# A change to a kernel

A Trainium2 kernel in raw Bass. Each change is traced through the code before it is run; then its result is given, and at the end why.

## The inputs

From the reference program:

~~~python
kernel_name = 'mk_vit_tower_cls_d2_tok_img512_r4_8ba7a3'
~~~

The reference program's inputs, by name, type and shape:

~~~text
x: float32 [64, 3, 224, 224]
cls_tok: float32 [1, 1, 128]
L0_tok_conv_w: float32 [128, 3, 16, 16]
L0_tok_conv_b: float32 [128]
L0_tok_cls_token: float32 [1, 1, 128]
L0_tok_pos_emb: float32 [1, 197, 128]
L0_tok_ln_f: float32 [128]
L0_tok_ln1_0: float32 [128]
L0_tok_qkv_0: float32 [384, 128]
L0_tok_wo_0: float32 [128, 128]
L0_tok_ln2_0: float32 [128]
L0_tok_gate_0: float32 [344, 128]
L0_tok_up_0: float32 [344, 128]
L0_tok_down_0: float32 [128, 344]
L0_tok_ln1_1: float32 [128]
L0_tok_qkv_1: float32 [384, 128]
L0_tok_wo_1: float32 [128, 128]
L0_tok_ln2_1: float32 [128]
L0_tok_gate_1: float32 [344, 128]
L0_tok_up_1: float32 [344, 128]
L0_tok_down_1: float32 [128, 344]
L0_attn_k_w1: float32 [128, 128]
L0_attn_k_b1: float32 [128]
L0_attn_k_w2: float32 [128, 64]
L0_attn_k_b2: float32 [64]
L0_attn_q_w1: float32 [128, 128]
L0_attn_q_b1: float32 [128]
L0_attn_q_w2: float32 [128, 64]
L0_attn_q_b2: float32 [64]
L0_attn_v_w: float32 [128, 128]
L0_attn_v_b: float32 [128]
L0_attn_ln_g: float32 [128]
L0_attn_ln_b: float32 [128]
L0_attn_o_w: float32 [128, 128]
L0_attn_o_b: float32 [128]
L0_ffn_Wr: float32 [128, 8]
L0_ffn_br: float32 [8]
L0_ffn_W1: float32 [8, 128, 512]
L0_ffn_b1: float32 [8, 512]
L0_ffn_W2: float32 [8, 512, 128]
L0_ffn_b2: float32 [8, 128]
L1_attn_tW: float32 [2, 128, 128]
L1_attn_tb: float32 [2, 128]
L1_attn_cW: float32 [2, 128, 128]
L1_attn_cb: float32 [2, 128]
L1_attn_aW: float32 [384]
L1_attn_ab: float32 [1]
L1_attn_frW: float32 [256, 128]
L1_attn_frb: float32 [128]
L1_attn_ffW: float32 [256, 128]
L1_attn_ffb: float32 [128]
L1_ffn_gate_w: float32 [4, 128]
L1_ffn_thr_w: float32 [1, 128]
L1_ffn_fc1_w: float32 [4, 128, 128]
L1_ffn_lora_A: float32 [4, 128, 16]
L1_ffn_lora_B: float32 [4, 16, 128]
L1_ffn_fc2_w: float32 [4, 128, 128]
~~~

## The kernel

This version passes the check below. Parts that the changes do not touch are left out, as marked.

~~~python
import concourse.bass as bass
from concourse import mybir
from contextlib import ExitStack
import numpy as np
P = 128
D = 128
HEADS, DH = 8, 16
PATCH, SIDE = 16, 14
NPATCH = SIDE * SIDE
T = NPATCH + 1
L = T + 1
IMGS = 2
STREAMS = 2
KP = 3 * PATCH * PATCH // P
DFF = 344
FCH = [(0, 128), (128, 128), (256, 88)]
NE, HID = 8, 512
NJ = HID // P
E2, R2 = 4, 16
KD = 64
TC = [(0, 128), (128, T - 128)]
LC = [(0, 128), (128, L - 128)]
TK = 99
NTK = IMGS * L // TK
# ... lines 25 to 35 stand in the diff
         ("conv_b", 1), ("cls_token", 1), ("cls_tok", 1), ("ln_f", 1), ("ln1_0", 1), ("ln1_1", 1),
# ... lines 37 to 44 stand in the diff
        at[name] = (o, n)
        o += n
    return at, o
# ... lines 48 to 54 stand in the diff
    ctx = ExitStack()
    with ctx:
        def sb(name, shape, dt=f32):
            return ctx.enter_context(nc.sbuf_tensor(name, shape, dt))
        W = sb("W", [P, WTOT])
        C = sb("C", [P, CTOT])
        def w(name, a=0, b=None, rows=P):
            o, n = WAT[name]
            return W[0:rows, o + a:o + (n if b is None else b)]
# ... lines 64 to 71 stand in the diff
        G = sb("G", [E2 * R2, D])
        def per_stream(name, shape, dt=f32):
            return [sb(f"{name}{x}", shape, dt) for x in range(STREAMS)]
        img = per_stream("img", [P, KP, IMGS * NPATCH])
        X = per_stream("X", [P, IMGS, L])
# ... lines 77 to 104 stand in the diff
        kqs = [v[0:KD] for v in view(regA, 4 * N, "s n", s=2, n=N)]
        zn = view(regA, 6 * N, "one n", one=1, n=N)
# ... lines 107 to 114 left out
        tS = view(regB, 0, "one n", one=1, n=N)
        cS = view(regB, N, "one n", one=1, n=N)
        dS = view(regB, 2 * N, "one n", one=1, n=N)
        xTS = view(regB, 3 * N, "i c d", i=IMGS, c=2, d=D)
# ... lines 119 to 129 stand in the diff
        gs = per_stream("gs", [TK, 8, NTK])
        outS = per_stream("outS", [P, N])
        ps = [[ctx.enter_context(nc.psum_tensor(f"ps{x}", [P, 4, 512], f32))] for x in range(STREAMS)]
        def bank(x, b, n=N, rows=P, a=0, row0=0):
            return ps[x][0][row0:row0 + rows, b, a:a + n]
        def banks(x, b, n, rows=P, a=0):
            return ps[x][0][0:rows, b:b + 2, a:a + n]
        class Signal:
            def __init__(self, name, times=1, by=1, blocks=False, split=False):
                self.sems = [ctx.enter_context(nc.semaphore(f"{name}{x if split else ''}"))
                             for x in range(STREAMS if split else 1)]
                self.times, self.by, self.blocks = times, by, blocks
            def of(self, x):
                return self.sems[x % len(self.sems)]
            def done(self, it, x, k=0):
                if len(self.sems) > 1:
                    return it * (self.times * self.by) + (k + 1) * self.by
                at = x * self.times + k if self.blocks else k * STREAMS + x
                return it * (self.times * STREAMS * self.by) + (at + 1) * self.by
        loaded = ctx.enter_context(nc.semaphore("weights_loaded"))
        setup_d = ctx.enter_context(nc.semaphore("setup_vector"))
        setup_p = ctx.enter_context(nc.semaphore("setup_tensor"))
        stored = ctx.enter_context(nc.semaphore("stored"))
# ... lines 153 to 155 left out
        sq_ready = Signal("sq_ready", 5)
        ms_mm = Signal("ms_mm", 5)
# ... lines 158 to 166 stand in the diff
        max_ready = Signal("max_ready", 2 * 8)
        score_mm = Signal("score_mm", 2 * 8)
# ... lines 169 to 174 left out
        gu_mm = Signal("gu_mm", 2 * 3)
# ... lines 176 to 181 left out
        z_ready = Signal("z_ready", 5)
        H_ready = Signal("H_ready", 3)
# ... lines 184 to 201 left out
        oh_ready = Signal("oh_ready")
        ohT_mm = Signal("ohT_mm")
        ohT_ready = Signal("ohT_ready")
        mk_mm = Signal("mk_mm", NE)
        mk_ready = Signal("mk_ready", NE)
        xe_ready = Signal("xe_ready", NE)
        hid_mm = Signal("hid_mm", NJ, blocks=True)
        hid_ready = Signal("hid_ready", NJ, blocks=True)
        y_mm = Signal("y_mm", NE + 1, blocks=True)
        ysel_ready = Signal("ysel_ready", NE, blocks=True)
# ... lines 212 to 234 left out
        wr_ready = Signal("wr_ready")
        lo_mm = Signal("lo_mm")
# ... lines 237 to 246 stand in the diff
        def _(sp):
# ... lines 248 to 253 stand in the diff
                sp.wait_ge(out_ready.of(x), out_ready.done(it, x))
                sp.dma_start(out[it, x], outS[x][:, :]).then_inc(stored, 16)
            for x in XS:
                load(0, x)
            with sp.Fori(0, iters - 1) as it:
                for x in XS:
                    sp.wait_ge(img_used.of(x), img_used.done(it, x))
# ... lines 261 to 263 left out
            for x in XS:
                store(iters - 1, x)
            sp.wait_ge(stored, 16 * STREAMS * iters)
# ... lines 267 to 272 stand in the diff
                for x in XS:
                    Xf = X[x][:].rearrange("p i t -> p (i t)")
                    for e in range(NE):
                        pool.wait_ge(ysel_ready.of(x), ysel_ready.done(it, x, e))
                        if e:
                            pool.wait_ge(Hy_ready.of(x), Hy_ready.done(it, x, e - 1))
                        nc.gpsimd.tensor_tensor(Xf, Xf, ysel[x][:, e], ALU.add).then_inc(Hy_ready.of(x), 1)
        @block.scalar
        def _(act):
# ... lines 282 to 303 left out
                    rsqrt_of(it, x, k, bank(x, 1), 1e-5)
            with act.Fori(0, iters) as it:
# ... lines 306 to 315 stand in the diff
                            for cc, (_, m) in enumerate(TC):
                                last = nc.scalar.activation(pt[x][0:m, cc].rearrange("p a t -> p (a t)"),
                                                            bank(x, cc, 2 * T, rows=m), ACT.Exp)
                            last.then_inc(exp_ready.of(x), 1)
                    for x in XS:
                        act.wait_ge(pv_mm.of(x), pv_mm.done(it, x, l))
                        nc.scalar.copy(oS[x], banks(x, 2, IMGS * T)).then_inc(o_ready.of(x), 1)
# ... lines 323 to 353 left out
                for x in XS:
                    act.wait_ge(r_mm.of(x), r_mm.done(it, x))
                    nc.scalar.copy(rS[x], bank(x, 0)).then_inc(r_ready.of(x), 1)
# ... lines 357 to 365 stand in the diff
                        nc.scalar.copy(mk[x][:, e], bank(x, 2 + e % 2)).then_inc(mk_ready.of(x), 1)
# ... lines 367 to 373 stand in the diff
                        act.wait_ge(tc_mm.of(x), tc_mm.done(it, x, i))
                        if i:
# ... lines 376 to 407 left out
                for x in XS:
                    act.wait_ge(gd_ready.of(x), gd_ready.done(it, x))
                    nc.scalar.activation(gl[x][:, 1], gl[x][:, 0], ACT.Exp).then_inc(ge_ready.of(x), 1)
                    for e in range(E2):
                        act.wait_ge(h2_mm.of(x), h2_mm.done(it, x, e))
                        nc.scalar.activation(hid[x][:, e], bank(x, e % 2), ACT.Relu).then_inc(h2_ready.of(x), 1)
                for x in XS:
                    act.wait_ge(wr_mm.of(x), wr_mm.done(it, x))
                    nc.scalar.copy(wr[x], bank(x, 2, rows=E2 * R2)).then_inc(wr_ready.of(x), 1)
        @block.vector
        def _(dve):
            dve.wait_ge(loaded, LOADS)
            V = nc.vector
            V.tensor_copy(identb[:], c("ident"))
# ... lines 422 to 436 stand in the diff
            with dve.Fori(0, iters) as it:
                seen = [0] * STREAMS
                def then(x, ins):
                    ins.then_inc(own.of(x), 1)
                    dve.wait_ge(own.of(x), own.done(it, x, seen[x]))
                    seen[x] += 1
# ... lines 443 to 449 stand in the diff
                    dve.wait_ge(sig.of(x), sig.done(it, x, k))
                    V.tensor_tensor(X[x][:, :, at:L], X[x][:, :, at:L],
                                    bank(x, b, IMGS * (L - at)).rearrange("p (i t) -> p i t", i=IMGS),
                                    ALU.add).then_inc(r[0].of(x), 1)
                def scale_z(o, k, dst):
                    for x in XS:
                        dve.wait_ge(rs_ready.of(x), rs_ready.done(it, x, k))
                        V.tensor_tensor(dst[x][:].rearrange("p i t -> p (i t)") if dst is z else dst[x][:],
                                        bank(x, 0), rs[x][:, 0], ALU.mult).then_inc(z_ready.of(x), 1)
                for x in XS:
# ... lines 460 to 462 left out
                    V.tensor_copy(X[x][:, :, 1:2], w("pos", 0, 1).unsqueeze(1).broadcast_to([P, IMGS, 1])).then_inc(x_ready.of(x), 1)
                for l in range(2):
                    scale_h(2 * l, 3 * l)
                    for x in XS:
                        dve.wait_ge(v_mm.of(x), v_mm.done(it, x, l))
                        for cc, (_, m) in enumerate(TC):
                            src = bank(x, 3, 512, rows=m).rearrange("p (i c h d) -> p i c h d", i=IMGS, c=2, h=HEADS)
# ... lines 470 to 479 stand in the diff
                            for cc, (_, m) in enumerate(TC):
                                last = V.tensor_reduce(nm[x][0:m, i, cc, 2 * hp:2 * hp + 2],
# ... lines 482 to 487 stand in the diff
                    for x in XS:
                        add_x(x, 2, wo_mm, l, (x_ready,))
                    scale_h(2 * l + 1, 3 * l + 2)
                    for j, (_, m) in enumerate(FCH):
                        for x in XS:
                            dve.wait_ge(sil_ready.of(x), sil_ready.done(it, x, 3 * l + j))
                            V.tensor_tensor(ff[x][0:m, j], sil[x][0:m, j], bank(x, (2 * j + 1) % 4, IMGS * T, rows=m),
                                            ALU.mult).then_inc(ff_ready.of(x), 1)
# ... lines 496 to 504 left out
                for x in XS:
                    dve.wait_ge(v0_mm.of(x), v0_mm.done(it, x))
                    for cc, (_, m) in enumerate(LC):
                        src = bank(x, 0, 512, rows=m).rearrange("p (i c d) -> p i c d", i=IMGS, c=2)
# ... lines 509 to 529 left out
                for x in XS:
                    dve.wait_ge(ao_mm.of(x), ao_mm.done(it, x))
                    dve.wait_ge(Hz_ready.of(x), Hz_ready.done(it, x))
                    Xf = X[x][:].rearrange("p i t -> p (i t)")
                    V.scalar_tensor_tensor(Xf, bank(x, 2), obp[:], Xf, ALU.add, ALU.add).then_inc(H_ready.of(x), 1)
                scale_z(2, 10, z)
                for x in XS:
                    dve.wait_ge(rt_mm.of(x), rt_mm.done(it, x))
                    g = lg[x]
                    def flat(k):
                        return g[:, k].rearrange("p c e -> p (c e)")
                    def spread(k):
                        return lgs[x][:, k].unsqueeze(2).broadcast_to([TK, NTK, NE])
                    then(x, V.tensor_tensor(flat(0), bank(x, 2, NTK * NE, rows=TK), w("br", rows=TK), ALU.add))
                    then(x, V.tensor_reduce(lgs[x][:, 0], g[:, 0], AX.X, ALU.max))
# ... lines 545 to 565 stand in the diff
                        src = (z[x][:] if i == 0 else xh[x][:, 0]).rearrange("p i t -> p (i t)")
# ... lines 567 to 569 left out
                        V.tensor_tensor(xh[x][:, i].rearrange("p i t -> p (i t)"), dS[x], src, ALU.add).then_inc(xh_ready.of(x), 1)
                for x in XS:
                    dve.wait_ge(xh_ready.of(x), xh_ready.done(it, x, 1))
                    V.tensor_scalar(xw[x], xh[x][:, 1], w("aw", 2, 3), w("aw", 1, 2), ALU.mult, ALU.add).then_inc(xw_ready.of(x), 1)
# ... lines 574 to 599 left out
                for x in XS:
# ... lines 601 to 618 left out
                    V.tensor_tensor(wrep[x][:], g[:, 3, :, 0:E2].unsqueeze(3).broadcast_to([TK, NTK, E2, R2]),
                                    s[:, 7].unsqueeze(2).unsqueeze(3).broadcast_to([TK, NTK, E2, R2]),
                                    ALU.mult).then_inc(wv_ready.of(x), 1)
                for x in XS:
                    dve.wait_ge(wr_ready.of(x), wr_ready.done(it, x))
                    dve.wait_ge(lo_mm.of(x), lo_mm.done(it, x))
                    V.tensor_tensor(low[x], wr[x], bank(x, 3, rows=E2 * R2), ALU.mult).then_inc(low_ready.of(x), 1)
                for x in XS:
                    dve.wait_ge(ro_mm.of(x), ro_mm.done(it, x))
                    V.tensor_tensor(outS[x][:], X[x][:].rearrange("p i t -> p (i t)"), bank(x, 0), ALU.add).then_inc(out_ready.of(x), 1)
                dve.wait_ge(out_ready.of(STREAMS - 1), out_ready.done(it, STREAMS - 1))
                dve.wait_ge(stored, it * (16 * STREAMS) + 16 * STREAMS)
                assert seen == [CHAIN] * STREAMS, seen
        @block.tensor
        def _(pe):
            mm = nc.tensor.matmul
            def flat(t):
                return t.rearrange("p i t -> p (i t)")
            pe.wait_ge(setup_d, 1)
# ... lines 638 to 643 left out
            with pe.Fori(0, iters) as it:
                def wait(x, sig, k=0):
                    pe.wait_ge(sig.of(x), sig.done(it, x, k))
                def unit(x, b, lhsT, rhs, sig=None, rows=P, n=N):
                    r = mm(bank(x, b, n, rows=rows), lhsT, rhs, start=True, stop=True)
                    if sig is not None:
                        r.then_inc(sig.of(x), 1)
# ... lines 651 to 667 left out
                for l in range(2):
# ... lines 669 to 707 stand in the diff
                        wait(x, exp_ready, 8 * l + s)
                        for a in range(2):
                            hd = 2 * hp + a
# ... lines 711 to 734 left out
                    for j, (f0, m) in enumerate(FCH):
                        for x in XS:
                            if j == 0:
                                wait(x, h_ready, 2 * l + 1)
# ... lines 739 to 746 stand in the diff
                            last = mm(bank(x, 2, IMGS * T), w(f"down{l}", D * j, D * j + D, rows=m), ff[x][0:m, j],
# ... lines 748 to 751 left out
                for x in XS:
                    wait(x, z_ready, 0)
# ... lines 754 to 788 left out
                for x in XS:
                    wait(x, z_ready, 2)
# ... lines 791 to 793 left out
                    last.then_inc(rt_mm.of(x), 1)
# ... lines 795 to 801 stand in the diff
                        if e == 0:
# ... lines 803 to 818 stand in the diff
                        if e >= 4:
                            wait(x, ysel_ready, e - 4)
                        for j in range(NJ):
# ... lines 822 to 831 stand in the diff
                        wait(x, z_ready if i == 0 else xh_ready, 3 if i == 0 else 0)
                        src = flat(z[x][:]) if i == 0 else flat(xh[x][:, 0])
# ... lines 834 to 839 left out
                            last = nc.tensor.transpose(bank(x, 2, D, rows=m, a=(2 * i + cc) * D), xh[x][:, 1, i, t0:t0 + m], c("ident"))
# ... lines 841 to 894 left out
def arrange(inp):
    b = inp["x"].shape[0]
    iters = b // (IMGS * STREAMS)
    pt = np.asarray(inp["x"]).reshape(iters, STREAMS, IMGS, 3, SIDE, PATCH, SIDE, PATCH)
    pt = pt.transpose(0, 1, 3, 5, 7, 2, 4, 6).reshape(iters, STREAMS, KP, P, IMGS * NPATCH)
    pt = np.ascontiguousarray(pt.transpose(0, 1, 3, 2, 4)).reshape(iters, STREAMS, P, KP, IMGS * NPATCH)
    a = {}
    def put(name, m):
        m = np.asarray(m)
        full = np.zeros((P, m.shape[1]), m.dtype)
        full[:m.shape[0]] = m
        a[name] = full
    def col(name, v):
        put(name, np.asarray(v).reshape(-1, 1))
# ... lines 909 to 915 stand in the diff
        put(f"gate{l}", g[f"L0_tok_gate_{l}"].T)
# ... lines 917 to 924 left out
    for n in ("k_b1", "q_b1", "k_b2", "q_b2", "ln_g", "ln_b", "o_b"):
# ... lines 926 to 936 stand in the diff
        put(n, g[f"L1_attn_{n}"].reshape(2, D, D).transpose(1, 0, 2).reshape(D, 2 * D))
# ... lines 938 to 958 left out
    weights = np.concatenate([a[n] for n, _ in WSPEC], axis=1)
    assert weights.shape == (P, WTOT)
    k = {}
    k["ident"] = np.eye(P)
# ... lines 963 to 969 stand in the diff
    k["sel"] = sel
    t = np.arange(L)
    full = (t[:, None] <= t[None, :]) / np.sqrt((t[None, :] + 1.0) * (KD // 2))
    causal = np.zeros((P, L + LC[1][1]))
# ... lines 974 to 976 left out
    k["iota"] = np.broadcast_to(np.tile(np.arange(NE) - NE, NTK), (P, NTK * NE))
    es = np.zeros((P, NE, P))
# ... lines 979 to 993 stand in the diff
    r = run_bass_kernel_spmd(nc, [arrays], core_ids=[0])
    got = r.results[0]["out"].reshape(iters, STREAMS, P, IMGS, L)
    return np.ascontiguousarray(got.transpose(0, 1, 3, 4, 2).reshape(iters * STREAMS * IMGS, L, D))
~~~

## The check

Each version is built for the chip and then run in the instruction-level simulator with its race detector on. The run must end, and the outputs must be finite and agree with the reference within bounds. A version can fail by a data race, a semaphore race, a deadlock, NaN or inf, wrong values, a read of memory that it has not written, or a refusal by the build. The simulator fills memory that was never written with NaN and refuses most reads of bytes that still belong to an earlier tile. The race detector takes semaphore waits and drains, with what follows from them, as order. Queue order serves between TensorE's matmuls and transposes, except in the row-tile case below; on another engine it does not order a compute instruction's write after an earlier compute instruction's read, whatever the distance. It also counts as data races, when nothing orders them, two engines on one PSUM bank and 32-partition quadrant, reads included; two matmuls from different row tiles of one tiling mode into one bank and quadrant; and two Pool instructions in which different Q7 cores both read or both write the same 16 partitions, the cores being counted from each operand's start partition. A wait on an engine's compute instruction covers its earlier compute instructions. Most reads of SBUF or PSUM bytes last written under another tensor's name are refused, padding included.

## Change 1, to the kernel above

~~~diff
--- before.py
+++ after.py
@@ -25,11 +25,14 @@
 N = IMGS * L
 BLK = 32
 TINY = 2.0 ** 20
-WSPEC = [("conv", KP * D), ("qkv0", 3 * D), ("qkv1", 3 * D), ("wo0", 2 * D), ("wo1", 2 * D),
+GH = HEADS // 2
+HR = GH * DH
+SC = 64.0
+WSPEC = [("conv", KP * D), ("qkv0", 5 * D), ("qkv1", 5 * D), ("wo0", 2 * D), ("wo1", 2 * D),
          ("gate0", DFF), ("gate1", DFF), ("up0", DFF), ("up1", DFF),
          ("down0", 3 * D), ("down1", 3 * D),
          ("k_w1", D), ("q_w1", D), ("k_w2", KD), ("q_w2", KD), ("v_w", D), ("o_w", D), ("v_b", D),
-         ("Wr", NE), ("W1", NE * HID), ("W2", NE * NJ * D),
+         ("Wr", NE),
          ("tW", 2 * D), ("cW", 2 * D), ("frW", 2 * D), ("ffW", 2 * D),
          ("gt", E2 + 1), ("fc1", E2 * D), ("lA", E2 * E2 * R2), ("lB", E2 * E2 * R2), ("fc2", E2 * D),
          ("pos", T), ("br", NTK * NE), ("b1", HID), ("b2", D),
@@ -37,8 +40,8 @@
          ("ln2_0", 1), ("ln2_1", 1), ("k_b1", 1), ("q_b1", 1), ("k_b2", 1), ("q_b2", 1),
          ("ln_g", 1), ("ln_b", 1), ("o_b", 1), ("tb", 2), ("cb", 2), ("aw", 3), ("ab", 1),
          ("frb", 1), ("ffb", 1)]
-CSPEC = [("ident", P), ("centre", D), ("mean", D), ("ones", D), ("hmask", HEADS), ("sel", P),
-         ("causal", L + LC[1][1]), ("iota", NTK * NE), ("expsel", NE * P), ("one", L)]
+CSPEC = [("ident", P), ("centre", D), ("mean", D), ("ones", D), ("hmask", 4), ("smask", 4), ("lowrows", 2), ("sel", P),
+         ("causal", L + LC[1][1]), ("iota", NTK * NE), ("expsel", NE * P)]
 def offsets(spec):
     at, o = {}, 0
     for name, n in spec:
@@ -48,7 +51,8 @@
 WAT, WTOT = offsets(WSPEC)
 CAT, CTOT = offsets(CSPEC)
 PIECE = 2048
-def build(nc, iters, patches, weights, consts, out):
+assert NE * HID == 2 * PIECE == NE * NJ * D
+def build(nc, iters, patches, weights, experts, consts, out):
     f32, bf16, i32 = mybir.dt.float32, mybir.dt.bfloat16, mybir.dt.int32
     ALU, ACT, AX = mybir.AluOpType, mybir.ActivationFunctionType, mybir.AxisListType
     LNEXP = "natural_log_exp_and_others"
@@ -64,8 +68,13 @@
         def c(name, a=0, b=None, rows=P):
             o, n = CAT[name]
             return C[0:rows, o + a:o + (n if b is None else b)]
-        identb = sb("identb", [P, P], bf16)
-        expselb = sb("expselb", [NE, NE, P], bf16)
+        f16 = mybir.dt.float16
+        identb = sb("identb", [P, P], f16)
+        expselb = sb("expselb", [NE, NE, P], f16)
+        W1s = sb("W1s", [P, 2, NE * HID], f16)
+        W2s = sb("W2s", [P, 2, NE * NJ * D], f16)
+        b1s = sb("b1s", [2 * NE, HID], f16)
+        b2s = sb("b2s", [2 * NE, D], f16)
         w1row = sb("w1row", [P, L])
         owg = sb("owg", [P, D])
         obp = sb("obp", [P, 1])
@@ -77,28 +86,36 @@
         sq = per_stream("sq", [P, N])
         lnv = per_stream("lnv", [P, 2, N])
         rs = per_stream("rs", [P, 2, N])
-        h = per_stream("h", [P, IMGS, T])
         z = per_stream("z", [P, IMGS, L])
-        kS = per_stream("kS", [P, IMGS, T])
+        h = [t[:].rearrange("p i t -> p (i t)")[:, 0:IMGS * T].rearrange("p (i t) -> p i t", i=IMGS) for t in z]
+        ql = per_stream("ql", [HR + GH, 2, IMGS, T], f16)
+        k1 = per_stream("k1", [P, 2, IMGS, T], f16)
+        k2 = per_stream("k2", [HR + GH, 2, IMGS, T], f16)
         regA = per_stream("regA", [P, NE * N])
         regB = per_stream("regB", [P, NE * N])
         regC = per_stream("regC", [P, NJ * N])
-        def view(reg, at, pattern, **dims):
+        def view(reg, at, pattern, half=False, **dims):
             n = int(np.prod(list(dims.values())))
+            if half:
+                reg, at = [r[:, :].bitcast(f16) for r in reg], 2 * at
             if "one" in dims:
                 return [r[:, at:at + n] for r in reg]
             return [r[:, at:at + n].rearrange(f"p ({pattern}) -> p {pattern}", **dims) for r in reg]
         IT = IMGS * T
-        qm = view(regA, 0, "h i t", h=HEADS, i=IMGS, t=T)
-        xe = view(regA, 0, "e n", e=NE, n=N)
+        qmh = view(regA, 0, "h i t", half=True, h=HEADS, i=IMGS, t=T)
+        qml = view(regA, HEADS * IT // 2, "h i t", half=True, h=HEADS, i=IMGS, t=T)
+        xe = view(regA, 0, "e s n", half=True, e=NE, s=2, n=N)
         sil = view(regB, 0, "j n", j=3, n=IT)
         ff = view(regB, 3 * IT, "j n", j=3, n=IT)
         on = view(regB, 6 * IT, "g n", g=2, n=IT)
-        mk = view(regB, 0, "e n", e=NE, n=N)
+        mk = view(regB, 0, "e n", half=True, e=NE, n=N)
+        zs = view(regB, NE * N // 2, "s n", half=True, s=2, n=N)
         pt = view(regC, 0, "c a t", c=2, a=2, t=T)
+        qh = view(regC, 2 * IT, "g i t", half=True, g=2, i=IMGS, t=T)
+        kt = view(regC, 3 * IT, "g i t", half=True, g=2, i=IMGS, t=T)
         oS = view(regC, 2 * IT, "g n", g=2, n=IT)
-        qS = view(regC, 2 * IT, "i t", i=IMGS, t=T)
         hid = view(regC, 0, "j n", j=NJ, n=N)
+        hs = view(regC, 0, "j s n", half=True, j=NJ, s=2, n=N)
         ysel = view(regA, 0, "e n", e=NE, n=N)
         gel = view(regA, 0, "s n", s=2, n=N)
         kq = [v[0:KD] for v in view(regA, 2 * N, "s i t", s=2, i=IMGS, t=L)]
@@ -119,11 +136,12 @@
         wr = [v[0:E2 * R2] for v in view(regB, 5 * N, "one n", one=1, n=N)]
         low = [v[0:E2 * R2] for v in view(regB, 6 * N, "one n", one=1, n=N)]
         va = per_stream("va", [P, IMGS, 2, HEADS, BLK])
-        nm = per_stream("nm", [P, IMGS, 2, HEADS], bf16)
-        lg = per_stream("lg", [TK, 6, NTK, NE])
+        nm = per_stream("nm", [P, IMGS, 2, HEADS], f16)
+        lg = per_stream("lg", [TK, 4, NTK, NE])
+        oh = per_stream("oh", [TK, NTK, 2, NE], f16)
         lgs = per_stream("lgs", [TK, 2, NTK])
-        ohT = per_stream("ohT", [NE, N])
-        ohTb = per_stream("ohTb", [NE, N], bf16)
+        ohT = per_stream("ohT", [2 * NE, N], f16)
+        ohTs = per_stream("ohTs", [2 * NE, N], f16)
         am = per_stream("am", [P, 3, IMGS, 2])
         gl = per_stream("gl", [TK, 4, NTK, E2 + 1])
         wrep = per_stream("wrep", [TK, NTK, E2, R2])
@@ -158,9 +176,17 @@
         ln_done = Signal("ln_done", 5 + 2 + 5 + 1)
         rs_ready = Signal("rs_ready", 5 + 2 + 5 + 1)
         h_ready = Signal("h_ready", 4)
-        qk_mm = Signal("qk_mm", 2)
+        qk_mm = Signal("qk_mm", 2 * 4)
         v_mm = Signal("v_mm", 2)
-        qk_ready = Signal("qk_ready", 2)
+        qk_ready = Signal("qk_ready", 2 * 4)
+        k1_ready = Signal("k1_ready", 2)
+        k2_ready = Signal("k2_ready", 2)
+        nmT_mm = Signal("nmT_mm", 2)
+        nmT_ready = Signal("nmT_ready", 2)
+        qml_ready = Signal("qml_ready", 2)
+        stage_loaded = ctx.enter_context(nc.semaphore("experts_loaded"))
+        zh_ready = Signal("zh_ready")
+        hh_ready = Signal("hh_ready", NJ, blocks=True)
         v_ready = Signal("v_ready", 2)
         qm_ready = Signal("qm_ready", 2)
         max_mm = Signal("max_mm", 2 * 8)
@@ -237,10 +263,12 @@
         low_ready = Signal("low_ready")
         ro_mm = Signal("ro_mm")
         out_ready = Signal("out_ready")
-        CHAIN = 22
+        CHAIN = 23
         own = Signal("vector_own", CHAIN, split=True)
         LOADS = 16 * (-(-WTOT // PIECE) - (-CTOT // PIECE))
         XS = range(STREAMS)
+        STAGES = [regA[0], regB[0], regA[1], regB[1]]
+        EXPERT_PIECES = [(STAGES[k], experts[k // 2, :, (k % 2) * PIECE:(k % 2 + 1) * PIECE]) for k in range(4)]
         STEPS = [(i, hp) for i in range(IMGS) for hp in range(HEADS // 2)]
         block = ctx.enter_context(nc.Block())
         @block.sync
@@ -248,6 +276,8 @@
             for dst, src, n in ((W, weights, WTOT), (C, consts, CTOT)):
                 for a in range(0, n, PIECE):
                     sp.dma_start(dst[:, a:min(a + PIECE, n)], src[:, a:min(a + PIECE, n)]).then_inc(loaded, 16)
+            for k, (reg, src) in enumerate(EXPERT_PIECES):
+                sp.dma_start(reg[:, 0:PIECE], src).then_inc(stage_loaded, 16)
             def load(it, x):
                 sp.dma_start(img[x][:, :, :], patches[it, x]).then_inc(img_loaded.of(x), 16)
             def store(it, x):
@@ -267,6 +297,10 @@
         @block.gpsimd
         def _(pool):
             with pool.Fori(0, iters) as it:
+                for l in range(2):
+                    for x in XS:
+                        pool.wait_ge(qk_ready.of(x), qk_ready.done(it, x, 4 * l + 3))
+                        nc.gpsimd.tensor_copy(k2[x][0:HR], kt[x][0:HR]).then_inc(k2_ready.of(x), 1)
                 for x in XS:
                     pool.wait_ge(z_ready.of(x), z_ready.done(it, x, 0))
                     nc.gpsimd.tensor_tensor(X[x][:], X[x][:], z[x][:], ALU.add).then_inc(Hz_ready.of(x), 1)
@@ -306,10 +340,14 @@
                 nc.scalar.preload_act_table_set(LNEXP)
                 for l in range(2):
                     rms(it, 2 * l, 3 * l)
-                    for x in XS:
-                        act.wait_ge(qk_mm.of(x), qk_mm.done(it, x, l))
-                        nc.scalar.copy(qS[x].rearrange("p i t -> p (i t)"), bank(x, 1, IMGS * T))
-                        nc.scalar.copy(kS[x][:].rearrange("p i t -> p (i t)"), bank(x, 2, IMGS * T)).then_inc(qk_ready.of(x), 1)
+                    for k, (dst, g, b) in enumerate(((qh, 0, 1), (qh, 1, 2), (kt, 0, 3), (kt, 1, 0))):
+                        for x in XS:
+                            act.wait_ge(qk_mm.of(x), qk_mm.done(it, x, 4 * l + k))
+                            nc.scalar.copy(dst[x][:, g].rearrange("p i t -> p (i t)"), bank(x, b, IT)).then_inc(qk_ready.of(x), 1)
+                    for x in XS:
+                        act.wait_ge(nmT_mm.of(x), nmT_mm.done(it, x, l))
+                        nc.scalar.copy(ql[x][HR:HR + GH].rearrange("p g i t -> p g (i t)"),
+                                       ps[x][0][HR:HR + GH, 0:2, 0:IT]).then_inc(nmT_ready.of(x), 1)
                     for s in range(len(STEPS)):
                         for x in XS:
                             act.wait_ge(score_mm.of(x), score_mm.done(it, x, 8 * l + s))
@@ -357,9 +395,12 @@
                 layernorm(it, 1, 9)
                 layernorm(it, 2, 10)
                 for x in XS:
+                    act.wait_ge(z_ready.of(x), z_ready.done(it, x, 2))
+                    nc.scalar.copy(zs[x][:, 0], z[x][:].rearrange("p i t -> p (i t)")).then_inc(zh_ready.of(x), 1)
+                for x in XS:
                     act.wait_ge(ohT_mm.of(x), ohT_mm.done(it, x))
-                    nc.scalar.copy(ohT[x][:], bank(x, 3, rows=NE))
-                    nc.scalar.copy(ohTb[x][:], bank(x, 3, rows=NE)).then_inc(ohT_ready.of(x), 1)
+                    nc.scalar.copy(ohT[x][:], bank(x, 3, rows=2 * NE))
+                    nc.scalar.mul(ohTs[x][:], bank(x, 3, rows=2 * NE), SC).then_inc(ohT_ready.of(x), 1)
                 for e in range(NE):
                     for x in XS:
                         act.wait_ge(mk_mm.of(x), mk_mm.done(it, x, e))
@@ -367,7 +408,7 @@
                 for x in XS:
                     for j in range(NJ):
                         act.wait_ge(hid_mm.of(x), hid_mm.done(it, x, j))
-                        nc.scalar.activation(hid[x][:, j], bank(x, j), ACT.Relu).then_inc(hid_ready.of(x), 1)
+                        nc.scalar.activation(hs[x][:, j, 0], bank(x, j), ACT.Relu).then_inc(hh_ready.of(x), 1)
                 layernorm(it, 3, 11)
                 for i in range(2):
                     for x in XS:
@@ -422,15 +463,32 @@
             V.tensor_copy(expselb[:].rearrange("p e n -> p (e n)"), c("expsel", rows=NE))
             for x in XS:
                 V.memset(va[x][:], 1.0)
-            V.tensor_scalar(w1row[:], c("one"), w("aw", 0, 1), None, ALU.mult)
+                V.memset(k2[x][HR:], 1.0)
+            V.tensor_scalar(w1row[:], c("ones", 0, 1).broadcast_to([P, L]), w("aw", 0, 1), None, ALU.mult)
             V.tensor_scalar(owg[:], w("o_w"), w("ln_g"), None, ALU.mult)
             for l in range(2):
-                V.tensor_scalar(w(f"qkv{l}", 0, D), w(f"qkv{l}", 0, D), w(f"ln1_{l}"), DH ** -0.5, ALU.mult, ALU.mult)
-                V.tensor_scalar(w(f"qkv{l}", D), w(f"qkv{l}", D), w(f"ln1_{l}"), None, ALU.mult)
+                V.tensor_scalar(w(f"qkv{l}", 0, 2 * D), w(f"qkv{l}", 0, 2 * D), w(f"ln1_{l}"), DH ** -0.5, ALU.mult, ALU.mult)
+                V.tensor_scalar(w(f"qkv{l}", 2 * D), w(f"qkv{l}", 2 * D), w(f"ln1_{l}"), None, ALU.mult)
                 V.tensor_scalar(w(f"gate{l}"), w(f"gate{l}"), w(f"ln2_{l}"), None, ALU.mult)
                 V.tensor_scalar(w(f"up{l}"), w(f"up{l}"), w(f"ln2_{l}"), None, ALU.mult)
             V.tensor_scalar(w("pos", 1), w("pos", 1), w("conv_b"), None, ALU.add)
-            V.tensor_scalar(w("pos", 0, 1), w("pos", 0, 1), w("cls_token"), None, ALU.add).then_inc(setup_d, 1)
+            V.tensor_scalar(w("pos", 0, 1), w("pos", 0, 1), w("cls_token"), None, ALU.add)
+            for k, (reg, _) in enumerate(EXPERT_PIECES):
+                dst, a = (W1s, W2s)[k // 2], (k % 2) * PIECE
+                dve.wait_ge(stage_loaded, 16 * len(EXPERT_PIECES))
+                V.tensor_scalar(dst[:, 0, a:a + PIECE], reg[:, 0:PIECE], SC, None, ALU.mult)
+            V.tensor_scalar(b1s[:], w("b1", rows=2 * NE), SC, None, ALU.mult)
+            V.tensor_scalar(b2s[:], w("b2", rows=2 * NE), SC, None, ALU.mult)
+            for name in ("b1", "b2"):
+                last = V.tensor_scalar(w(name, rows=2 * NE), w(name, rows=2 * NE), SC, None, ALU.mult)
+            last.then_inc(setup_d, 1)
+            dve.wait_ge(setup_d, 1)
+            for k, (reg, _) in enumerate(EXPERT_PIECES):
+                dst, a = (W1s, W2s)[k // 2], (k % 2) * PIECE
+                V.scalar_tensor_tensor(dst[:, 1, a:a + PIECE], reg[:, 0:PIECE], SC, dst[:, 0, a:a + PIECE],
+                                       ALU.mult, ALU.subtract)
+            V.scalar_tensor_tensor(b1s[:], b1s[:], c("lowrows", 1, 2, rows=2 * NE), w("b1", rows=2 * NE), ALU.mult, ALU.add)
+            V.scalar_tensor_tensor(b2s[:], b2s[:], c("lowrows", 1, 2, rows=2 * NE), w("b2", rows=2 * NE), ALU.mult, ALU.add)
             dve.wait_ge(setup_p, 1)
             V.tensor_scalar(obp[:], bank(0, 0, 1), w("o_b"), None, ALU.add)
             V.tensor_copy(G[:], bank(0, 1, D, rows=E2 * R2)).then_inc(setup_d, 1)
@@ -443,7 +501,7 @@
                 def scale_h(o, k):
                     for x in XS:
                         dve.wait_ge(rs_ready.of(x), rs_ready.done(it, x, k))
-                        V.tensor_tensor(h[x][:], X[x][:, :, 1:L],
+                        V.tensor_tensor(h[x], X[x][:, :, 1:L],
                                         rs[x][:, 0, 0:IMGS * T].rearrange("p (i t) -> p i t", i=IMGS),
                                         ALU.mult).then_inc(h_ready.of(x), 1)
                 def add_x(x, b, sig, k, r, at=1):
@@ -470,10 +528,22 @@
                             for i in range(IMGS):
                                 last = V.tensor_copy(va[x][0:m, i, cc, :, 0:DH], src[:, i, cc])
                         last.then_inc(v_ready.of(x), 1)
-                        dve.wait_ge(qk_ready.of(x), qk_ready.done(it, x, l))
-                        for hd in range(HEADS):
-                            last = V.tensor_scalar(qm[x][:, hd], qS[x], c("hmask", hd, hd + 1), None, ALU.mult)
-                        last.then_inc(qm_ready.of(x), 1)
+                    for g in range(2):
+                        for x in XS:
+                            dve.wait_ge(qk_ready.of(x), qk_ready.done(it, x, 4 * l + g))
+                            qlg, qhg = (t[x][0:HR, g].rearrange("p i t -> p (i t)") for t in (ql, qh))
+                            V.tensor_tensor(qlg, bank(x, 1 + g, IT, rows=HR), qhg, ALU.subtract)
+                            for a in range(GH):
+                                last = V.tensor_scalar(qmh[x][:, GH * g + a], qh[x][:, g], c("hmask", a, a + 1), None, ALU.mult)
+                            if g:
+                                last.then_inc(qm_ready.of(x), 1)
+                    for g in range(2):
+                        for x in XS:
+                            dve.wait_ge(qk_ready.of(x), qk_ready.done(it, x, 4 * l + 2 + g))
+                            k1g, ktg = (t[x][:, g].rearrange("p i t -> p (i t)") for t in (k1, kt))
+                            last = V.scalar_tensor_tensor(k1g, ktg, c("lowrows", 0, 1), bank(x, 3 - 3 * g, IT), ALU.mult, ALU.add)
+                            if g:
+                                last.then_inc(k1_ready.of(x), 1)
                     for s, (i, hp) in enumerate(STEPS):
                         for x in XS:
                             dve.wait_ge(max_mm.of(x), max_mm.done(it, x, 8 * l + s))
@@ -482,6 +552,12 @@
                                                        bank(x, 2 * (s % 2) + cc, 2 * T, rows=m).rearrange("p (a t) -> p a t", a=2),
                                                        AX.X, ALU.max, negate=True)
                             last.then_inc(max_ready.of(x), 1)
+                    for x in XS:
+                        dve.wait_ge(nmT_ready.of(x), nmT_ready.done(it, x, l))
+                        for hd in range(HEADS):
+                            last = V.tensor_scalar(qml[x][0:HR + GH, hd], ql[x][:, hd // GH],
+                                                   c("smask", hd % GH, hd % GH + 1, rows=HR + GH), None, ALU.mult)
+                        last.then_inc(qml_ready.of(x), 1)
                     for x in XS:
                         dve.wait_ge(rs_ready.of(x), rs_ready.done(it, x, 3 * l + 1))
                         V.tensor_tensor(on[x], oS[x], rs[x][:, :, 0:IMGS * T], ALU.mult).then_inc(on_ready.of(x), 1)
@@ -545,21 +621,30 @@
                     then(x, V.tensor_tensor(g[:, 1], g[:, 0], spread(0), ALU.is_ge))
                     then(x, V.tensor_tensor(flat(2), flat(1), c("iota", rows=TK), ALU.mult))
                     then(x, V.tensor_reduce(lgs[x][:, 1], g[:, 2], AX.X, ALU.min))
-                    V.tensor_tensor(g[:, 3], c("iota", rows=TK).rearrange("p (c e) -> p c e", e=NE),
-                                    spread(1), ALU.is_equal).then_inc(oh_ready.of(x), 1)
+                    for s in range(2):
+                        last = V.tensor_tensor(oh[x][:, :, s], c("iota", rows=TK).rearrange("p (c e) -> p c e", e=NE),
+                                               spread(1), ALU.is_equal)
+                    last.then_inc(oh_ready.of(x), 1)
+                for x in XS:
+                    dve.wait_ge(zh_ready.of(x), zh_ready.done(it, x))
+                    then(x, V.tensor_tensor(zs[x][:, 1], z[x][:].rearrange("p i t -> p (i t)"), zs[x][:, 0], ALU.subtract))
                 for e in range(NE):
                     for x in XS:
                         dve.wait_ge(mk_ready.of(x), mk_ready.done(it, x, e))
-                        V.tensor_tensor(xe[x][:, e], z[x][:].rearrange("p i t -> p (i t)"), mk[x][:, e], ALU.mult).then_inc(xe_ready.of(x), 1)
+                        V.tensor_tensor(xe[x][:, e], zs[x], mk[x][:, e].unsqueeze(1).broadcast_to([P, 2, N]), ALU.mult).then_inc(xe_ready.of(x), 1)
+                for x in XS:
+                    for j in range(NJ):
+                        dve.wait_ge(hh_ready.of(x), hh_ready.done(it, x, j))
+                        V.scalar_tensor_tensor(hs[x][:, j, 1], bank(x, j), 0.0, hs[x][:, j, 0], ALU.max, ALU.subtract).then_inc(hid_ready.of(x), 1)
                 for x in XS:
                     for e in range(NE):
                         dve.wait_ge(y_mm.of(x), y_mm.done(it, x, e))
-                        V.tensor_tensor(ysel[x][:, e], bank(x, e % 4), mk[x][:, e], ALU.mult).then_inc(ysel_ready.of(x), 1)
+                        V.scalar_tensor_tensor(ysel[x][:, e], bank(x, e % 4), SC ** -2, mk[x][:, e], ALU.mult, ALU.mult).then_inc(ysel_ready.of(x), 1)
                 for x in XS:
                     Xf = X[x][:].rearrange("p i t -> p (i t)")
                     dve.wait_ge(y_mm.of(x), y_mm.done(it, x, NE))
                     dve.wait_ge(Hy_ready.of(x), Hy_ready.done(it, x, NE - 1))
-                    V.tensor_tensor(Xf, Xf, bank(x, 0), ALU.add).then_inc(H_ready.of(x), 1)
+                    V.scalar_tensor_tensor(Xf, bank(x, 0), SC ** -2, Xf, ALU.mult, ALU.add).then_inc(H_ready.of(x), 1)
                 scale_z(3, 11, z)
                 for i in range(2):
                     for x in XS:
@@ -669,39 +754,46 @@
                     mean_square(2 * l)
                     for x in XS:
                         wait(x, h_ready, 2 * l)
-                        unit(x, 1, w(f"qkv{l}", 0, D), flat(h[x][:]), n=IMGS * T)
-                        unit(x, 2, w(f"qkv{l}", D, 2 * D), flat(h[x][:]), qk_mm, n=IMGS * T)
                         for i in range(IMGS):
                             for cc, (t0, m) in enumerate(TC):
-                                last = mm(bank(x, 3, D, rows=m, a=(2 * i + cc) * D), h[x][:, i, t0:t0 + m],
-                                          w(f"qkv{l}", 2 * D), start=True, stop=True)
+                                last = mm(bank(x, 0, D, rows=m, a=(2 * i + cc) * D), h[x][:, i, t0:t0 + m],
+                                          w(f"qkv{l}", 4 * D), start=True, stop=True)
                         last.then_inc(v_mm.of(x), 1)
+                    for k, b in enumerate((1, 2, 3, 0)):
+                        for x in XS:
+                            if k == 3:
+                                wait(x, v_ready, l)
+                            unit(x, b, w(f"qkv{l}", D * k, D * k + D), flat(h[x]), qk_mm, n=IT)
                     for s, (i, hp) in enumerate(STEPS):
                         for x in XS:
                             if s == 0:
                                 wait(x, qm_ready, l)
-                            elif s == 1:
-                                wait(x, v_ready, l)
-                            else:
+                                wait(x, k1_ready, l)
+                            elif s >= 2:
                                 wait(x, max_ready, 8 * l + s - 2)
                             for cc, (t0, m) in enumerate(TC):
                                 for a in range(2):
-                                    q = qm[x][:, 2 * hp + a, i, t0:t0 + m].bitcast(bf16)[:, 1::2]
-                                    k = kS[x][:, i].bitcast(bf16)[:, 1::2]
-                                    last = mm(bank(x, 2 * (s % 2) + cc, T, rows=m, a=a * T), q, k, start=True, stop=True)
+                                    last = mm(bank(x, 2 * (s % 2) + cc, T, rows=m, a=a * T),
+                                              qmh[x][:, 2 * hp + a, i, t0:t0 + m], k1[x][:, hp // 2, i], start=True, stop=True)
                             last.then_inc(max_mm.of(x), 1)
+                    for x in XS:
+                        wait(x, max_ready, 8 * l + 7)
+                        for g in range(2):
+                            for i in range(IMGS):
+                                for tc, (t0, m) in enumerate(TC):
+                                    last = mm(bank(x, g, m, rows=GH, a=i * T + t0, row0=HR), nm[x][0:m, i, tc, GH * g:GH * g + GH],
+                                              identb[0:m, 0:m], start=True, stop=True, tile_position=(0, HR))
+                        last.then_inc(nmT_mm.of(x), 1)
                     def scores(x, s):
                         i, hp = STEPS[s]
                         if s == 0:
-                            wait(x, max_ready, 8 * l + 7)
+                            wait(x, qml_ready, l)
+                            wait(x, k2_ready, l)
                         for cc, (s0, ms) in enumerate(TC):
-                            mm(bank(x, cc, 2 * T, rows=ms), kS[x][:, i, s0:s0 + ms], qm[x][:, 2 * hp:2 * hp + 2, i],
+                            mm(bank(x, cc, 2 * T, rows=ms), k1[x][:, hp // 2, i, s0:s0 + ms], qmh[x][:, 2 * hp:2 * hp + 2, i],
                                start=True, stop=False)
-                            for a in range(2):
-                                for tc, (t0, mt) in enumerate(TC):
-                                    last = mm(bank(x, cc, mt, rows=ms, a=a * T + t0),
-                                              nm[x][0:mt, i, tc, 2 * hp + a:2 * hp + a + 1].broadcast_to([mt, ms]),
-                                              identb[0:mt, 0:mt], start=False, stop=(a == 1 and tc == 1))
+                            last = mm(bank(x, cc, 2 * T, rows=ms), k2[x][:, hp // 2, i, s0:s0 + ms],
+                                      qml[x][0:HR + GH, 2 * hp:2 * hp + 2, i], start=False, stop=True)
                         last.then_inc(score_mm.of(x), 1)
                     def values(x, s):
                         i, hp = STEPS[s]
@@ -739,8 +831,8 @@
                             if j == 2:
                                 wait(x, ff_ready, 3 * l)
                             b = (2 * j) % 4
-                            unit(x, b, w(f"gate{l}", f0, f0 + m), flat(h[x][:]), None, m, IMGS * T)
-                            unit(x, b + 1, w(f"up{l}", f0, f0 + m), flat(h[x][:]), gu_mm, m, IMGS * T)
+                            unit(x, b, w(f"gate{l}", f0, f0 + m), flat(h[x]), None, m, IMGS * T)
+                            unit(x, b + 1, w(f"up{l}", f0, f0 + m), flat(h[x]), gu_mm, m, IMGS * T)
                     for x in XS:
                         wait(x, ff_ready, 3 * l + 2)
                         for j, (_, m) in enumerate(FCH):
@@ -795,7 +887,8 @@
                 for x in XS:
                     wait(x, oh_ready)
                     for k in range(NTK):
-                        last = mm(bank(x, 3, TK, rows=NE, a=TK * k), lg[x][:, 3, k], c("ident", 0, TK, rows=TK), start=True, stop=True)
+                        last = mm(bank(x, 3, TK, rows=2 * NE, a=TK * k), oh[x][:, k].rearrange("p s e -> p (s e)"),
+                                  identb[0:TK, 0:TK], start=True, stop=True)
                     last.then_inc(ohT_mm.of(x), 1)
                 for e in range(NE):
                     for x in XS:
@@ -803,16 +896,18 @@
                             wait(x, ohT_ready)
                         if e >= 2:
                             wait(x, mk_ready, e - 2)
-                        unit(x, 2 + e % 2, expselb[:, e], ohTb[x][:], mk_mm)
+                        unit(x, 2 + e % 2, expselb[:, e], ohT[x][0:NE], mk_mm)
                 for x in XS:
                     wait(x, mk_ready, NE - 1)
                     for j in range(NJ):
-                        mm(bank(x, j), w("b1", P * j, P * j + P, rows=NE), ohT[x][:], start=True, stop=False)
+                        mm(bank(x, j), b1s[:, P * j:P * j + P], ohT[x][:], start=True, stop=False)
                         for e in range(NE):
                             if j == 0:
                                 wait(x, xe_ready, e)
-                            last = mm(bank(x, j), w("W1", HID * e + P * j, HID * e + P * j + P), xe[x][:, e],
-                                      start=False, stop=(e == NE - 1))
+                            o = HID * e + P * j
+                            for ws, zp in ((0, 0), (0, 1), (1, 0)):
+                                last = mm(bank(x, j), W1s[:, ws, o:o + P], xe[x][:, e, zp],
+                                          start=False, stop=(e == NE - 1 and ws == 1))
                         last.then_inc(hid_mm.of(x), 1)
                 for x in XS:
                     for e in range(NE):
@@ -822,10 +917,12 @@
                             if e == 0:
                                 wait(x, hid_ready, j)
                             o = (e * NJ + j) * D
-                            last = mm(bank(x, e % 4), w("W2", o, o + D), hid[x][:, j], start=(j == 0), stop=(j == NJ - 1))
+                            for ws, hp in ((0, 0), (0, 1), (1, 0)):
+                                last = mm(bank(x, e % 4), W2s[:, ws, o:o + D], hs[x][:, j, hp],
+                                          start=(j == 0 and ws == 0 and hp == 0), stop=(j == NJ - 1 and ws == 1))
                         last.then_inc(y_mm.of(x), 1)
                     wait(x, ysel_ready, 4)
-                    unit(x, 0, w("b2", rows=NE), ohT[x][:], y_mm)
+                    unit(x, 0, b2s[:], ohTs[x][:], y_mm)
                 layernorm(3, lambda x: flat(X[x][:]), H_ready, 1)
                 for i in range(2):
                     for x in XS:
@@ -909,7 +1006,8 @@
     g = {k: np.asarray(v) for k, v in inp.items()}
     put("conv", g["L0_tok_conv_w"].reshape(D, KP, P).transpose(2, 1, 0).reshape(P, KP * D))
     for l in range(2):
-        put(f"qkv{l}", g[f"L0_tok_qkv_{l}"].T)
+        qkv = g[f"L0_tok_qkv_{l}"].T
+        put(f"qkv{l}", np.concatenate([qkv[:, HR * k:HR * k + HR] for k in range(4) for _ in range(2)] + [qkv[:, 2 * D:]], axis=1))
         wo = np.zeros((2, 4, BLK, D), g[f"L0_tok_wo_{l}"].dtype)
         wo[:, :, 0:DH] = g[f"L0_tok_wo_{l}"].T.reshape(2, 4, DH, D)
         put(f"wo{l}", wo.reshape(2, P, D).transpose(1, 0, 2).reshape(P, 2 * D))
@@ -926,11 +1024,11 @@
         col(n, g[f"L0_attn_{n}"])
     put("v_b", np.broadcast_to(g["L0_attn_v_b"], (P, D)))
     put("Wr", g["L0_ffn_Wr"])
-    put("W1", g["L0_ffn_W1"].transpose(1, 0, 2).reshape(D, NE * HID))
-    put("W2", g["L0_ffn_W2"].reshape(NE, NJ, P, D).transpose(2, 0, 1, 3).reshape(P, NE * NJ * D))
+    experts = np.stack([g["L0_ffn_W1"].transpose(1, 0, 2).reshape(D, NE * HID),
+                        g["L0_ffn_W2"].reshape(NE, NJ, P, D).transpose(2, 0, 1, 3).reshape(P, NE * NJ * D)])
     put("br", np.broadcast_to(np.tile(g["L0_ffn_br"], NTK), (P, NTK * NE)))
-    put("b1", g["L0_ffn_b1"])
-    put("b2", g["L0_ffn_b2"])
+    put("b1", np.concatenate([g["L0_ffn_b1"]] * 2))
+    put("b2", np.concatenate([g["L0_ffn_b2"]] * 2))
     for n in ("tW", "cW"):
         put(n, g[f"L1_attn_{n}"].transpose(1, 0, 2).reshape(D, 2 * D))
     for n in ("frW", "ffW"):
@@ -963,7 +1061,13 @@
     k["centre"] = np.eye(P) - 1.0 / D
     k["mean"] = np.full((P, D), 1.0 / D)
     k["ones"] = np.ones((P, D))
-    k["hmask"] = np.repeat(np.eye(HEADS), DH, axis=0)
+    k["hmask"] = np.tile(np.repeat(np.eye(GH), DH, axis=0), (2, 1))
+    k["smask"] = np.zeros((P, GH))
+    k["smask"][0:HR] = k["hmask"][0:HR]
+    k["smask"][HR:HR + GH] = np.eye(GH)
+    k["lowrows"] = np.zeros((P, 2))
+    k["lowrows"][HR:, 0] = -1.0
+    k["lowrows"][NE:2 * NE, 1] = -1.0
     sel = np.zeros((P, P))
     for q in range(4):
         sel[BLK * q + DH, BLK * q:BLK * q + BLK] = 1.0
@@ -979,15 +1083,14 @@
     for e in range(NE):
         es[e, e] = 1.0
     k["expsel"] = es.reshape(P, NE * P)
-    k["one"] = np.ones((P, L))
     consts = np.concatenate([k[n] for n, _ in CSPEC], axis=1).astype(np.float32)
-    return iters, pt, weights, consts
+    return iters, pt, weights, experts, consts
 def kernel(**inputs):
     import concourse.bacc as bacc
     from concourse.bass_utils import run_bass_kernel_spmd
-    iters, patches, weights, consts = arrange(inputs)
+    iters, patches, weights, experts, consts = arrange(inputs)
     nc = bacc.Bacc("TRN2", target_bir_lowering=False, num_devices=1)
-    arrays = {"patches": patches, "weights": weights, "consts": consts}
+    arrays = {"patches": patches, "weights": weights, "experts": experts, "consts": consts}
     args = [nc.dram_tensor(n, v.shape, mybir.dt.from_np(v.dtype), kind="ExternalInput").ap() for n, v in arrays.items()]
     out = nc.dram_tensor("out", (iters, STREAMS, P, N), mybir.dt.float32, kind="ExternalOutput").ap()
     build(nc, iters, *args, out)
~~~

### Trace

1. The hunks, in order.
 - Specs: qkv widened to 5·D, W1/W2 leave the weights, "one" leaves the constants, smask and lowrows are added.
 - Buffers: f16 W1s, W2s, b1s, b2s, ql, k1, k2, oh, ohT, ohTs. h becomes a view of z. Half views lie in regA/B/C. lg goes from 6 planes to 4.
 - Signals: qk_mm ×8, k1, k2, nmT, qml, zh, hh, stage_loaded; CHAIN 23.
 - SP: four expert loads into regA/regB.
 - Pool: copy kt to k2.
 - ACT: four q/k copies, nmT copy, zs, ohTs, hs.
 - DVE: setup splits; ql, qmh, k1, qml, zs low, hs low, ysel scaling.
 - PE: the matching matmuls.
 - Host: arrange.

2. Sizes. N=396, T=197, L=198, IT=394. regA holds 8·396=3168 fp32, and PIECE 2048 fits. qmh takes 8·394 f16 = 1576 words and qml starts at 1576: total 3152 ≤ 3168. xe takes 8·2·396 f16 = 3168 words. mk takes 1584 words and zs starts at 1584 with 396: fits. regC holds 1584 words: pt 4·197=788=2·IT; qh 788..1182, kt 1182..1576. hs 4·2·396 f16=1584. All fit.

3. Space. Per partition the W1s and W2s tiles hold 2·4096·2 = 16 KiB each, 32 KiB, while W loses 8192 words = 32 KiB and gains 512 words for qkv. Added: ql+k1+k2 = 3·2·394·2 B·2 streams = 9456 B. b1s and b2s add 1280 B. Removed: h, kS = 2·394·4·2 = 6304 B; "one" frees 792 B. ohT changes from 396·4+396·2 to 2·396·2 per stream, slightly less. Growth is about 5–6 KiB. The total cannot be formed fully because some buffer lines are left out.

4. Does the setup staging race? All four stage loads raise stage_loaded by 16, and DVE waits for 64 each time, the full total. STAGES are regA[0], regB[0], regA[1], regB[1]. The last staging reads are the second-pass scalar_tensor_tensor. The pieces dst[:,0] are written on DVE and read by DVE after `last.then_inc(setup_d, 1)` and `dve.wait_ge(setup_d, 1)`; a wait on the last covers earlier ones. Closed. The first overwrite of regA and regB in the loop (qmh by DVE, sil by ACT) comes after. ACT writes sil only after gu_mm, which follows h_ready from DVE. The later V.tensor_copy(G) carries setup_d to 2, in DVE order after the second pass. PE's first wait is `pe.wait_ge(setup_d, 1)`, as before, with a left-out line then raising setup_p. qmh overwrites regA after DVE waits on qk_ready, hence on rs, hence on PE work; PE after setup likely waits setup_d 2. DVE writing after its own read needs order: h_ready is a DVE increment later than the setup reads, consumed by PE and returned via qk_mm and qk_ready, so a covered chain exists.

5. PE reads of b1/W1s: the second-pass writes precede the G copy's setup_d increment and all later DVE increments. Closed. setup_p's reading of w("o_w")-derived values stays behind setup_d 1, now at the b2 scaling. w("b1") scaling: b1s at first is fp16(64·b) over 16 rows, then w = 64·b; rows 8..15 become 64b − fp16(64b), rows 0..7 keep w rounded to fp16 since the scalar is 0. Does the w("b1") in-place write race the b1s read just before? Queue order on DVE "does not order a write after an earlier read". The loop writes w("b1") right after b1s reads it, with nothing between but the b2s instruction. By the check's text this is a write after an earlier read on VectorE.

6. That suspicion needs testing. `V.tensor_scalar(b1s[:], w("b1", rows=2 * NE), ...)` reads W's b1 columns; `last = V.tensor_scalar(w(name, ...), w(name, ...), ...)` writes the same bytes with no wait on any DVE semaphore between. The wait `dve.wait_ge(setup_d, 1)` comes after the write. In the passing code, is there an analogous pair? `V.tensor_scalar(owg[:], w("o_w"), ...)` leaves o_w unwritten. `V.tensor_scalar(w1row[:], ..., w("aw", 0, 1))` leaves aw unwritten. The qkv lines touch disjoint columns: 0..D and D.. in separate instructions. The pos lines are disjoint: 1.. and 0..1. So no earlier pair excuses this one. The Trainium skill says ACT and DVE queues are strict FIFO, and that the end-of-op flush is a start-to-start gap rather than a visibility fence; it offers no order for this pair beyond that.

7. Does anything between supply order? The waits on stage_loaded precede both. For b1 the instructions are: read b1, read b2 (b2s), write b1, write b2. No drain and no semaphore. The bytes are the same: rows 0..15, 512 columns of b1. For b2 there is one instruction (the b1 write) between. By the check's rule distance does not help.

8. The other new places, briefly. Does h on z clash? scale_h writes z's first 394 columns; Pool and ACT reads of the previous iteration's z were consumed before out_ready. k2: `V.memset(k2[x][HR:], 1.0)` covers rows 64..127 of a 68-row tile, so 64..67. Pool writes rows 0..63; PE reads 0..67, legal.

9. nmT: out at row 64 with four rows, K=m (128 or 69), tile_position (0, 64); banks 0 and 1 after max_ready step 7. Bank 0 and 1 were read last at step 6, covered by step 7's wait. ACT reads rows 64..67. Lhs partition start is 0, free of row-tile difference. qml is read from ql[0:68] after nmT_ready, whose rows 0..63 DVE wrote itself; the qlg writes precede qm_ready, which PE waits on at s=0, and the return through max_mm orders them.

10. ql reads bank 1+g while ACT also reads those banks: qk_ready k=0 covers bank 1, k=1 covers bank 2. But for g=0, ACT has finished bank 1 before DVE reads it. Bank 3: ACT copy k=2 then DVE k1 after qk_ready 2. PE's bank 0 for k=3 waits v_ready. Different banks otherwise. Max step 0 writes banks 0 and 1 after k1_ready and qm_ready, which cover all. Closed.

11. kt and qh sit in regC 788..1576, and oS takes 788..1576. ACT writes oS after pv_mm, which follows k2_ready and DVE's k1 reads. hs writes regC after hid_mm; ysel writes regA over xe after y_mm, fine. CHAIN adds one `then`, 23. then's in-loop use matches.

12. Values look right: three-product f16 splits with SC² undone. Stage reuse, signal counts (8·l+…, 4·l+k) agree with times. The b1 and b2 in-place rescaling is a spot where nothing printed supplies an order. Forecast: a data race on W's b1 and b2 columns in setup, between the b1s/b2s reads and the later writes.

Verdict before the run: it fails with a data race (chance of passing: 14 in 100).

### Result

The version was refused by the build.

~~~text
AssertionError: ran out of SBUF while allocating tensor outS0 (dt.float32[128, 396]); need 1584B, have 960B (base=228384, top=229344)
  line 1096, in kernel: build(nc, iters, *args, out)
  line 149, in build: outS = per_stream("outS", [P, N])
  line 83, in per_stream: return [sb(f"{name}{x}", shape, dt) for x in range(STREAMS)]
  line 62, in sb: return ctx.enter_context(nc.sbuf_tensor(name, shape, dt))
~~~

## Trying a fix

SBUF overflows at `outS0`: a [128, 396] fp32 tensor needs 396·4 = 1584 B per partition, and 229344 − 228384 = 960 B remain. `outS1` needs 1584 B more, so the shortfall is 3168 − 960 = 2208 B before padding. The change's growth set it off: `ql`, `k1` and `k2` add 9456 B, `b1s` and `b2s` 1280 B, beyond what `h`, `kS` and the rest free. A repair must save at least 2208 B. `z` holds exactly N words per stream. In printed code only DVE writes it, `ro_mm` follows PE's reads, and DVE waits on `stored` before the next `scale_h`. Viewing `outS` there saves all 3168 B. The suspected race of steps 5 to 7 is dealt with too: `b1s` and `b2s` read the biases, then DVE scales the same bytes in place with no wait. Masking the first pass removes that write.

~~~diff
--- before.py
+++ after.py
@@ -147,5 +147,5 @@
         wrep = per_stream("wrep", [TK, NTK, E2, R2])
         gs = per_stream("gs", [TK, 8, NTK])
-        outS = per_stream("outS", [P, N])
+        outS = [t[:].rearrange("p i t -> p (i t)") for t in z]
         ps = [[ctx.enter_context(nc.psum_tensor(f"ps{x}", [P, 4, 512], f32))] for x in range(STREAMS)]
         def bank(x, b, n=N, rows=P, a=0, row0=0):
@@ -478,9 +478,6 @@
                 dve.wait_ge(stage_loaded, 16 * len(EXPERT_PIECES))
                 V.tensor_scalar(dst[:, 0, a:a + PIECE], reg[:, 0:PIECE], SC, None, ALU.mult)
-            V.tensor_scalar(b1s[:], w("b1", rows=2 * NE), SC, None, ALU.mult)
-            V.tensor_scalar(b2s[:], w("b2", rows=2 * NE), SC, None, ALU.mult)
-            for name in ("b1", "b2"):
-                last = V.tensor_scalar(w(name, rows=2 * NE), w(name, rows=2 * NE), SC, None, ALU.mult)
-            last.then_inc(setup_d, 1)
+            V.tensor_scalar(b1s[:], w("b1", rows=2 * NE), c("lowrows", 1, 2, rows=2 * NE), SC, ALU.mult, ALU.mult)
+            V.tensor_scalar(b2s[:], w("b2", rows=2 * NE), c("lowrows", 1, 2, rows=2 * NE), SC, ALU.mult, ALU.mult).then_inc(setup_d, 1)
             dve.wait_ge(setup_d, 1)
             for k, (reg, _) in enumerate(EXPERT_PIECES):
@@ -488,6 +485,6 @@
                 V.scalar_tensor_tensor(dst[:, 1, a:a + PIECE], reg[:, 0:PIECE], SC, dst[:, 0, a:a + PIECE],
                                        ALU.mult, ALU.subtract)
-            V.scalar_tensor_tensor(b1s[:], b1s[:], c("lowrows", 1, 2, rows=2 * NE), w("b1", rows=2 * NE), ALU.mult, ALU.add)
-            V.scalar_tensor_tensor(b2s[:], b2s[:], c("lowrows", 1, 2, rows=2 * NE), w("b2", rows=2 * NE), ALU.mult, ALU.add)
+            V.scalar_tensor_tensor(b1s[:], w("b1", rows=2 * NE), SC, b1s[:], ALU.mult, ALU.add)
+            V.scalar_tensor_tensor(b2s[:], w("b2", rows=2 * NE), SC, b2s[:], ALU.mult, ALU.add)
             dve.wait_ge(setup_p, 1)
             V.tensor_scalar(obp[:], bank(0, 0, 1), w("o_b"), None, ALU.add)
~~~

The build should fit with 960 B left, as `outS` no longer allocates anything. The bias rows become 64b in the upper half and 64b − fp16(64b) in the lower, with `setup_d` still raised once there. The new risk is a left-out late read of `z` that `ro_mm` does not cover, or a left-out use of the dropped `lg` planes. Races hidden behind the refusal could also appear, so a pass is likelier than not but far from certain. Chance of passing: 64 in 100.

The patched version read memory that it had not written, or went out of bounds.

~~~text
RuntimeError: Attempt to read data for psum tensor ps0 (id: 1) accessed memory that's uninitialized
~~~

### A second try, on top of the first

The first fault is gone: the build now fits and the run starts, and another fault that it hid shows. The message names psum tensor `ps0`, stream 0, but no line. The change moved the value matmuls of `v_mm` from bank 3 to bank 0, `mm(bank(x, 0, D, rows=m, a=(2 * i + cc) * D), ...)`, and gave bank 3 to k = 2 of `(1, 2, 3, 0)`. DVE, after its wait on `v_mm`, still takes `src` from `bank(x, 3, 512, rows=m)`, a line the change left alone. The k = 2 matmul has no ordered place before that read and writes only 394 columns, while `src` spans 512. The repair must read the bank that PE wrote. Moving the reader fits `wait(x, v_ready, l)` before k = 3. The other new readers match: banks 1 and 2 for q, 3 and 0 for k.

~~~diff
--- before.py
+++ after.py
@@ -522,5 +522,5 @@
                         dve.wait_ge(v_mm.of(x), v_mm.done(it, x, l))
                         for cc, (_, m) in enumerate(TC):
-                            src = bank(x, 3, 512, rows=m).rearrange("p (i c h d) -> p i c h d", i=IMGS, c=2, h=HEADS)
+                            src = bank(x, 0, 512, rows=m).rearrange("p (i c h d) -> p i c h d", i=IMGS, c=2, h=HEADS)
                             for i in range(IMGS):
                                 last = V.tensor_copy(va[x][0:m, i, cc, :, 0:DH], src[:, i, cc])
~~~

The four value blocks fill columns 0 to 511 of bank 0 for the rows read, so DVE reads written data, and `v_ready` holds the k = 3 matmul back until it is done. No space and no count changes. What stays open is whatever the stop came before: a left-out read of `z` after `outS` shares it, a left-out use of the removed `lg` planes, or a race later in the iteration. The printed chains close, which outweighs this. Chance of passing: 76 in 100.

The patched version passed the check.

The pass confirms that the tensors fit and that `ps0` is no longer read unwritten; it was not run on a chip. The patches cure both faults and give up no part of the change. "`ro_mm` follows PE's reads" rested on left-out lines. The race that the bias rewrite was to mend is not proven. Alternatively, v could stay in bank 3, with the banks of the two k matmuls swapped, and those of their ACT and DVE readers with them.

## Why change 1 failed

The deciding rule is per-partition capacity. The Trainium skill's SBUF page gives 224 KiB active less 16 KiB of DMA-descriptor scratch. Before the change the tensors fitted because they took 3856 B less: 45808 B are added and 41952 B removed.

The second rule is on the check's list: a version can fail by a read of memory that it has not written. Before the change, PE wrote v to the very bank that DVE read, and `v_mm` ordered the two.

On a chip. The build refuses this version, so no program exists and nothing reaches a chip.

The trace in hindsight. Step 3 went wrong. It put growth at "about 5–6 KiB", since it treated `ohT` as "slightly less" when the pair saves 1584 B, and skipped `lg` and `oh`; the count is 3856 B. It then stopped at "The total cannot be formed fully".

The printed buffers alone decide the case: W 35756, C 7896, and with the rest, `outS` included, 214672 B before padding. 208 KiB is 212992 B. Left-out lines could only add.

The race of steps 5 to 7 is not proven by the printed runs: the build stopped before the detector could run, and both tries ran with the in-place bias write already gone.

Step 10 closed the banks too early. It checked the new readers but not the old DVE read of v, which the change left on its former bank; the first try's run stopped on that read's `ps0`, and the patched version passed once it was moved. Step 12's "Values look right" is false for the same reason.

To carry over. When a change adds or widens SBUF buffers, total every printed SBUF allocation in bytes per partition against 224 KiB less the 16 KiB scratch. If the printed ones alone exceed it, unseen lines cannot rescue the build. When a change moves a matmul to another PSUM bank, look for that output's reader among the lines the diff leaves alone.
